# A change to a kernel

A Trainium2 kernel in raw Bass. Each change is traced through the code before it is run; then its result is given, and at the end why.

## The inputs

From the reference program:

~~~python
kernel_name = 'mk_metaformer_d2_conv_nhwc128_r4_13f1d5'
~~~

The reference program's inputs, by name, type and shape:

~~~text
x: float32 [1, 128, 128, 32]
L0_conv_mask: float32 [1, 128, 128]
L0_conv_ln1_w: float32 [32]
L0_conv_ln1_b: float32 [32]
L0_conv_pi_w: float32 [32, 32]
L0_conv_pi_b: float32 [32]
L0_conv_gi_w: float32 [32, 32]
L0_conv_gi_b: float32 [32]
L0_conv_ln2_w: float32 [16]
L0_conv_ln2_b: float32 [16]
L0_conv_po_w: float32 [16, 32]
L0_conv_po_b: float32 [32]
L0_conv_go_w: float32 [16, 32]
L0_conv_go_b: float32 [32]
L0_ffn_W: float32 [32, 32]
L0_ffn_V: float32 [32, 32]
L0_ffn_gamma: float32 [32]
L0_ffn_beta: float32 [32]
L1_conv_mask: float32 [1, 128, 128]
L1_conv_ln_in_w: float32 [32]
L1_conv_ln_in_b: float32 [32]
L1_conv_w_ap: float32 [32, 32]
L1_conv_b_ap: float32 [32]
L1_conv_w_ag: float32 [32, 32]
L1_conv_b_ag: float32 [32]
L1_conv_w_bp: float32 [32, 32]
L1_conv_b_bp: float32 [32]
L1_conv_w_bg: float32 [32, 32]
L1_conv_b_bg: float32 [32]
L1_conv_ln_out_w: float32 [32]
L1_conv_ln_out_b: float32 [32]
L1_conv_w_z: float32 [32, 32]
L1_conv_b_z: float32 [32]
L1_conv_w_g: float32 [32, 32]
L1_conv_b_g: float32 [32]
L1_ffn_router_w: float32 [32, 8]
L1_ffn_router_b: float32 [8]
L1_ffn_expert_w: float32 [8, 32, 32]
L1_ffn_expert_b: float32 [8, 32]
~~~

## The kernel

This version passes the check below. Parts that the changes do not touch are left out, as marked.

~~~python
from contextlib import ExitStack
import concourse.bass as bass
from concourse import mybir
ALU = mybir.AluOpType
ACT = mybir.ActivationFunctionType
AX = mybir.AxisListType
F32 = mybir.dt.float32
BF16 = mybir.dt.bfloat16
I32 = mybir.dt.int32
P = 128
C = 32
D2 = C // 2
S = P // C
TILES = P // S
GROUP = 4
GROUPS = TILES // GROUP
BANK = 512
EXPERTS = 8
CHUNK = 16
NCHUNKS = P * P // CHUNK
EPS_LN = 1e-5
EPS_C = 1e-6
STEPS = 16
POOL_SLOTS = 1
SAME = 2.0 ** -22
RAW = {"A": (0, 64), "C": (64, 192), "G": (192, 224), "Z": (224, 256), "R": (256, 264),
       "E": (264, 520), "W": (520, 552), "V": (552, 584), "gamma": (584, 585), "beta": (585, 586)}
NRAW = 586
RAW_O = (520, 584)
NROW = 584
LN_OF = {"A": 0, "C": 1, "G": 1, "Z": 2, "R": None, "E": None}
def build(nc, a, out):
    ctx = ExitStack()
    with ctx:
        def sb(name, shape, dt=F32):
            return ctx.enter_context(nc.sbuf_tensor(name, shape, dt))
        def sem(name):
            return ctx.enter_context(nc.semaphore(name))
# ... lines 39 to 95 left out
        rows_a = sb("rows_a", [P, 2, S, C], BF16)
        bst = sb("bst", [P, GROUPS, 6])
        mv = sb("mv", [P, 2])
        bn = sb("bn", [P, 12])
# ... lines 100 to 111 left out
        ps = ctx.enter_context(nc.psum_tensor("ps", [P, 8 * BANK], F32))
        def bank(b, n=1):
            return ps[:, b * BANK:(b + n) * BANK]
# ... lines 115 to 157 left out
        y_added = sem("y_added")
        d_logits = sem("d_logits")
        chosen = sem("chosen")
        d_exp = sem("d_exp")
# ... lines 162 to 170 left out
        def chain(eng, ins):
            steps[0] += 1
            ins.then_inc(dve_step, 1)
            eng.wait_ge(dve_step, steps[0])
        class Norm:
            def __init__(self, name, chans, scale, eps):
                self.chans, self.scale, self.eps = chans, scale, eps
                self.meaned = sem(name + "_meaned")
                self.centred = sem(name + "_centred")
                self.squared = sem(name + "_squared")
                self.varied = sem(name + "_varied")
                self.rooted = sem(name + "_rooted")
                self.done = sem(name + "_done")
        QUARTERS = 4
        QT = P // QUARTERS
        def tok(t, q, chans):
            v = t.rearrange("p (j c) -> p j c", c=chans)
            return v[:, q * QT:(q + 1) * QT, :]
        def bcast(v, n):
            return v.unsqueeze(2).to_broadcast([P, v.shape[1], n])
        def norm_dve(dve, nm, src, ready):
            cbuf = centred[:, 0:P * nm.chans]
            sbuf = squares[:, 0:P * nm.chans]
            def second(q):
                dve.wait_ge(nm.squared, q + 1)
                dve.tensor_reduce(var[:, q * QT:(q + 1) * QT], tok(sbuf, q, nm.chans), AX.X,
                                  ALU.add).then_inc(nm.varied, 1)
            for q in range(QUARTERS):
                ready(q)
                cols = slice(q * QT, (q + 1) * QT)
# ... lines 201 to 205 left out
            second(1)
            dve.wait_ge(nm.meaned, QUARTERS)
            dve.wait_ge(nm.centred, QUARTERS - 1)
            q = QUARTERS - 1
            dve.tensor_tensor(tok(cbuf, q, nm.chans), src(q), bcast(mean[:, q * QT:(q + 1) * QT], nm.chans),
                              ALU.subtract).then_inc(nm.centred, 1)
            second(2)
            second(3)
            dve.wait_ge(nm.varied, QUARTERS)
            dve.tensor_scalar(sd[:, :], var[:, :], nm.scale / nm.chans, nm.eps, ALU.mult,
                              ALU.add).then_inc(nm.varied, 1)
# ... lines 217 to 223 left out
        def norm_pool(pool, nm, src):
            cbuf = centred[:, 0:P * nm.chans]
            for q in range(QUARTERS - 1):
                pool.wait_ge(nm.meaned, q + 1)
                pool.tensor_tensor(tok(cbuf, q, nm.chans), src(q),
                                   bcast(mean[:, q * QT:(q + 1) * QT], nm.chans),
                                   ALU.subtract).then_inc(nm.centred, 1)
        def norm_act(act, nm, meanwhile=None):
            n = QT * nm.chans
            for q in range(QUARTERS):
                act.wait_ge(nm.centred, q + 1)
                act.activation(squares[:, q * n:(q + 1) * n], centred[:, q * n:(q + 1) * n],
                               ACT.Square).then_inc(nm.squared, 1)
            if meanwhile:
                meanwhile()
            act.wait_ge(nm.varied, QUARTERS + 1)
            act.activation(var[:, :], sd[:, :], ACT.Sqrt).then_inc(nm.rooted, 1)
        PIECES = ((0, 32), (32, 64), (64, 96), (96, 128))
        LAST = len(PIECES) - 1
        def piece(t, p):
            lo, hi = PIECES[p]
            return t[:, lo:hi]
        def tokens(t, p, chans):
            lo, hi = PIECES[p]
            return t.rearrange("p (j c) -> p j c", c=chans)[:, lo:hi, :]
        def take_mean(dve, nm, src, p, ready, centre=False):
            ready(p)
            chain(dve, dve.tensor_reduce(piece(sums, p), piece(src, p), AX.X, ALU.add))
            dve.tensor_scalar(piece(mean, p), piece(sums, p), 1.0 / nm.chans, None,
                              ALU.mult).then_inc(nm.meaned, 1)
            if centre:
                dve.wait_ge(nm.meaned, p + 1)
                take_centre(dve, nm, src, p)
        def take_centre(eng, nm, src, p):
            eng.tensor_tensor(tokens(centred[:, 0:P * nm.chans], p, nm.chans), piece(src, p),
                              bcast(piece(mean, p), nm.chans), ALU.subtract).then_inc(nm.centred, 1)
        def pool_centre(pool, nm, src, p):
            pool.wait_ge(nm.meaned, p + 1)
            take_centre(pool, nm, src, p)
        def take_square(act, nm, p):
            act.wait_ge(nm.centred, p + 1)
            lo, hi = PIECES[p]
            act.activation(squares[:, lo * nm.chans:hi * nm.chans], centred[:, lo * nm.chans:hi * nm.chans],
                           ACT.Square).then_inc(nm.squared, 1)
        def take_var(dve, nm, p):
            dve.wait_ge(nm.squared, p + 1)
            chain(dve, dve.tensor_reduce(piece(var, p), tokens(squares[:, 0:P * nm.chans], p, nm.chans), AX.X,
                                         ALU.add))
            dve.tensor_scalar(piece(sd, p), piece(var, p), nm.scale / nm.chans, nm.eps, ALU.mult,
                              ALU.add).then_inc(nm.varied, 1)
        def take_root(act, nm, p):
            act.wait_ge(nm.varied, p + 1)
            act.activation(piece(var, p), piece(sd, p), ACT.Sqrt).then_inc(nm.rooted, 1)
        def take_rstd(dve, nm, p):
            dve.wait_ge(nm.rooted, p + 1)
            r2, nw = piece(rstd2, p), piece(newton, p)
            chain(dve, dve.reciprocal(r2, piece(var, p)))
            chain(dve, dve.tensor_tensor(nw, r2, r2, ALU.mult))
            chain(dve, dve.scalar_tensor_tensor(nw, nw, -0.5, piece(sd, p), ALU.mult, ALU.mult))
            dve.scalar_tensor_tensor(piece(rstd, p), nw, 1.5, r2, ALU.add, ALU.mult).then_inc(nm.done, 1)
        def fused_dve(dve, nm, src, ready, scale, gate, centre=False, meanwhile=None, late=None):
            def mean_of(p):
                take_mean(dve, nm, src, p, ready, centre)
            def rstd_of(p):
                take_rstd(dve, nm, p)
                dve.wait_ge(nm.done, p + 1)
# ... lines 290 to 313 left out
            rstd_of(3)
            with dve.Fori(2, GROUPS // 2) as it:
                for b in range(2):
                    scale(2 * it + b, b, False)
                    gate(2 * it + b - 2, b, False)
            if late:
                late()
            gate(GROUPS - 2, 0, False)
            gate(GROUPS - 1, 1, False)
        def fused_pool(pool, nm, src, work):
            for p in range(len(PIECES)):
                pool_centre(pool, nm, src, p)
            with pool.Fori(0, GROUPS // 2) as it:
                work(2 * it, 0, False)
                work(2 * it + 1, 1, False)
        def fused_act(act, nm, copy, gate, meanwhile=None):
# ... lines 330 to 345 left out
            gate(2, 0, False)
            for g in range(4, GROUPS):
                copy(g, g % 2, False)
                gate(g - 1, (g - 1) % 2, False)
            gate(GROUPS - 1, 1, False)
        both = dict(scale=1.0 + EPS_LN, eps=EPS_LN * EPS_C)
        n_a = Norm("na", C, **both)
# ... lines 353 to 357 left out
        def x_q(q):
            return x[:, q * QT:(q + 1) * QT, :]
        prod_t = prod[:, :].rearrange("p (c j) -> p j c", j=P)
        class Proj:
            def __init__(self, name):
                self.scaled = sem(name + "_scaled")
                self.turned = sem(name + "_turned")
                self.copied = sem(name + "_copied")
                self.projected = sem(name + "_projected")
                self.gates = sem(name + "_gates")
                self.masked = sem(name + "_masked")
                self.used = sem(name + "_used")
                self.added = sem(name + "_added")
        p_a, p_o, p_b, p_c, p_z, p_d = (Proj(n) for n in ("pa", "po", "pb", "pc", "pz", "pd"))
        def groups(eng, head, tail, last=True):
            head(0, 0, True)
            head(1, 1, True)
            tail(0, 0, True)
            with eng.Fori(1, GROUPS // 2) as it:
                head(2 * it, 0, False)
                tail(2 * it - 1, 1, False)
                head(2 * it + 1, 1, False)
                tail(2 * it, 0, False)
            tail(GROUPS - 1, 1, False)
        def groups_straight(eng, head, tail):
            for g in range(GROUPS):
                head(g, g % 2, g < 2)
                if g:
                    tail(g - 1, (g - 1) % 2, g - 1 < 2)
            tail(GROUPS - 1, 1, False)
        def groups_ahead(eng, head, tail):
            head(0, 0, True)
            head(1, 1, True)
            for g in (2, 3):
                head(g, g % 2, False)
                tail(g - 2, g % 2, True)
            with eng.Fori(2, GROUPS // 2) as it:
                head(2 * it, 0, False)
                tail(2 * it - 2, 0, False)
                head(2 * it + 1, 1, False)
                tail(2 * it - 1, 1, False)
            tail(GROUPS - 2, 0, False)
            tail(GROUPS - 1, 1, False)
        def nothing(g, s, early):
            pass
        def scale_group(dve, pj, width):
            ntok = 16
            def f(g, s, early):
                if not early:
                    dve.wait_ge(pj.turned, g - 1)
                src = centred[:, 0:P * width].rearrange("p (g t c) -> p g t c", t=ntok, c=width)
                r = rstd[:, :].rearrange("p (g t) -> p g t", t=ntok)
                dst = xn[:, s, :, :].rearrange("p a b -> p (a b)")[:, 0:ntok * width]
                rg = r[:, bass.ds(g, 1), :].rearrange("p a t -> p (a t)")
                dve.tensor_tensor(dst.rearrange("p (t c) -> p t c", c=width),
                                  src[:, bass.ds(g, 1), :, :].rearrange("p a t c -> p (a t) c"),
                                  bcast(rg, width), ALU.mult).then_inc(pj.scaled, 1)
            return f
        def turn_group(pe, pj, tiles=GROUP):
            def f(g, s, early):
                pe.wait_ge(pj.scaled, g + 1)
                if not early:
                    pe.wait_ge(pj.copied, g - 1)
                for t in range(tiles):
                    ins = pe.transpose(bank(s)[:, t * P:(t + 1) * P], xn[:, s, t, :], ident[:, :])
                ins.then_inc(pj.turned, 1)
            return f
        def copy_group(act, pj, tiles=GROUP):
            def f(g, s, early):
                act.wait_ge(pj.turned, g + 1)
                if not early:
                    act.wait_ge(pj.projected, g - 1)
                act.activation(xt[:, s, 0:tiles, :].rearrange("p a b -> p (a b)"),
                               bank(s)[:, 0:tiles * P], ACT.Copy).then_inc(pj.copied, 1)
            return f
        def row(v):
            return v.rearrange("(a n) -> a n", a=1)
        def col(v):
            return v.rearrange("(n a) -> n a", a=1)
        def weights_a():
            return [(lnv[:, 0:1], col(a["L0_conv_ln1_w"])),
                    (raw[0:C, 0:C], a["L0_conv_pi_w"]),
                    (raw[0:C, C:2 * C], a["L0_conv_gi_w"]),
                    (lnv[:, 1:2], col(a["L0_conv_ln1_b"])),
                    (raw[C:C + 1, 0:C], row(a["L0_conv_pi_b"])),
                    (raw[C:C + 1, C:2 * C], row(a["L0_conv_gi_b"]))]
# ... lines 444 to 467 left out
        def _(sp):
            def load_x(q):
                sp.dma_start(x_q(q), a["x"][0, :, q * QT:(q + 1) * QT, :]).then_inc(ld_x[q], 16)
            load_x(0)
            load_x(1)
            for dst, src in weights_a()[3:]:
                sp.dma_start(dst, src).then_inc(ld_a, 16)
            load_x(2)
            load_x(3)
            sp.dma_start(mask_a[:, :], a["L0_conv_mask"][0]).then_inc(ld_m, 16)
            for dst, src in weights():
                sp.dma_start(dst, src).then_inc(ld_w, 16)
            sp.dma_start(mask_c[:, :], a["L1_conv_mask"][0]).then_inc(ld_mc, 16)
            for g in range(GROUPS):
                sp.wait_ge(p_d.added, 4 * (g + 1))
                sp.dma_start(out[0, :, 16 * g:16 * g + 16, :], x[:, 16 * g:16 * g + 16, :]).then_inc(stored, 16)
            sp.wait_ge(stored, 16 * GROUPS)
        def split_rows(eng, chained, lo, hi):
            c = slice(lo, hi)
            chained(eng, eng.tensor_copy(b_hi[:, c], b_full[:, c]))
            chained(eng, eng.tensor_tensor(b_rest[:, c], b_full[:, c], b_hi[:, c], ALU.subtract))
            chained(eng, eng.tensor_copy(b_mid[:, c], b_rest[:, c]))
            chained(eng, eng.tensor_tensor(b_rest2[:, c], b_rest[:, c], b_mid[:, c], ALU.subtract))
            chained(eng, eng.tensor_copy(rows[0:1, c], b_hi[0:1, c]))
            chained(eng, eng.tensor_copy(rows[32:33, c], b_mid[32:33, c]))
            chained(eng, eng.tensor_copy(rows[64:65, c], b_rest2[64:65, c]))
        def block_diag(eng, dst, src, blk, nb, cols):
            return eng.tensor_tensor(dst, src.unsqueeze(1).to_broadcast([P, nb, cols]),
                                     blk[:, :].unsqueeze(2).to_broadcast([P, nb, cols]), ALU.mult)
        @block.gpsimd
        def _(pool):
            psteps = [0]
            def then(eng, ins):
                psteps[0] += 1
                ins.then_inc(pool_step, 1)
                eng.wait_ge(pool_step, psteps[0])
            def select(t, w, op, fill, base, mult, pattern):
                v = t[:, :].rearrange("p (a b) -> p a b", b=w) if w else t[:, :]
                return pool.affine_select(out=v, in_=v, compare_op=op, fill=fill, base=base,
                                          pattern=pattern, channel_multiplier=mult)
# ... lines 508 to 523 left out
            def mask_gated(pj, msk, chans, per):
                def f(g, s, early):
                    n = 16 // per
                    for h in range(per):
                        pool.wait_ge(pj.used, per * g + h + 1)
                        m = msk[:, :].rearrange("p (g k) -> p g k", k=n)[:, bass.ds(per * g + h, 1), :]
                        v = gated[:, 0:chans, :].rearrange("p o (g k) -> p g o k", k=n)
                        v = v[:, bass.ds(per * g + h, 1), :, :].rearrange("p a o k -> p (a o) k")
                        pool.tensor_tensor(v, v, m.to_broadcast([P, chans, n]), ALU.mult).then_inc(pj.masked, 1)
                return f
# ... lines 534 to 541 left out
            def add_out(pj):
                def f(g, s, early):
                    pool.wait_ge(pj.used, g + 1)
                    v = x[:, :, :].rearrange("p (g t) c -> p g (t c)", t=16)[:, bass.ds(g, 1), :]
                    v = v.rearrange("p a n -> p (a n)")
                    pool.tensor_tensor(v, v, sg[:, s, :], ALU.add).then_inc(pj.added, 1)
                return f
            def mask_and_add(g, s, early):
                pool.wait_ge(p_o.used, g + 1)
                m = mask_a[:, :].rearrange("p (g t) -> p g t", t=16)[:, bass.ds(g, 1), :]
                v = sg[:, s, :].rearrange("p (t o) -> p t o", o=C)
                pool.tensor_tensor(v, v, bcast(m.rearrange("p a t -> p (a t)"), C),
                                   ALU.mult).then_inc(p_o.masked, 1)
                pool.wait_ge(p_o.masked, g + 1)
                add_out(p_o)(g, s, early)
            with pool.Fori(0, GROUPS // 2) as it:
                mask_and_add(2 * it, 0, False)
                mask_and_add(2 * it + 1, 1, False)
# ... lines 560 to 571 left out
            def scale_d(p):
                pool.wait_ge(n_d.done, p + 1)
                lo, hi = PIECES[p]
                for g in range(lo // 16, hi // 16):
                    scale_group(pool, p_d, C)(g, g % 2, g < 2)
# ... lines 577 to 582 left out
            def reduce_experts(u, s):
# ... lines 584 to 598 left out
                pool.tensor_tensor(v, v, m[:, :, 0, :], ALU.add).then_inc(p_d.added, 1)
            with pool.Fori(0, TILES // 2) as it:
                reduce_experts(2 * it, 0)
                reduce_experts(2 * it + 1, 1)
        def flat(t, J):
            return t[:, bass.ds(J, 1), :].rearrange("p a i -> p (a i)") if not isinstance(J, int) else t[:, J, :]
        def sweep_pe(pe, stepped, state, base):
            def summed(st, k, b):
                return bank(2 + 2 * st + b)[:, 0:P]
            def step(st, k, b):
                J = CHUNK * st + k
                pe.matmul(summed(st, k, b), w_bs[:, :], flat(x_cm, J), start=True, stop=False,
                          skip_group_check=True)
                pe.wait_ge(state[st], base + k)
                pe.matmul(summed(st, k, b), v_t[:, :], flat(y_cm, J - 1), start=False, stop=True,
                          skip_group_check=True).then_inc(stepped[st], 1)
# ... lines 615 to 631 left out
        def sweep_act(act, stepped, state, base):
            for k in range(CHUNK):
                for st in range(2):
                    act.wait_ge(stepped[st], base + k + 1)
                    act.activation(y_cm[:, CHUNK * st + k, :], bank(2 + 2 * st + k % 2)[:, 0:P],
                                   ACT.Sigmoid, bias=bn[:, 9:10]).then_inc(state[st], 1)
        def keep_ends(dve, signal):
            dve.tensor_copy(ends[:, 1:P + 1], y_cm[:, 2 * CHUNK - 1, :])
            dve.tensor_copy(ends[:, P + 1:2 * P + 1], y_cm[:, CHUNK - 1, :]).then_inc(signal, 1)
        def logits_at(q):
            return 0 if isinstance(q, int) and q == 0 else QUARTERS - q
        @block.tensor
        def _(pe):
            def repeat(dst, src, lhs, signal=None):
                ins = pe.matmul(dst, lhs, src, start=True, stop=True, skip_group_check=True)
                if signal:
                    ins.then_inc(signal, 1)
# ... lines 649 to 654 left out
            def bias_into(b, key, start=True):
                lo, hi = RAW_O if key == "O" else RAW[key]
                r = rows[:, lo:hi]
                n = hi - lo
# ... lines 659 to 663 left out
                elif key in ("O", "C"):
# ... lines 665 to 667 left out
                    pe.matmul(b.rearrange("p (h s o) -> p h s o", h=2, s=k), ones_b[:, :], v, start=True,
                              stop=False, skip_group_check=True)
                else:
                    k = BANK // n
                    pe.matmul(b.rearrange("p (k o) -> p k o", k=k), ones_b[:, :],
                              r.unsqueeze(1).to_broadcast([P, k, n]), start=True, stop=False,
                              skip_group_check=True)
            def project(pj, key, mms, per, used_gap):
                def f(g, s, early):
                    pe.wait_ge(pj.copied, g + 1)
                    if not early:
                        pe.wait_ge(pj.used, g - 1)
                    if s == 1 and key == "O":
                        pe.wait_ge(n_o.centred, len(PIECES))
                    for h in range(2):
# ... lines 683 to 691 left out
            pe.wait_ge(w_scaled, 1)
            pe.wait_ge(p_a.copied, GROUPS)
            repeat(bank(6), raw_s[:, 0:BANK], rep32[:, :])
            repeat(bank(7)[:, 0:NRAW - BANK], raw_s[:, BANK:NRAW], rep32[:, :])
            repeat(bank(7)[:, NRAW - BANK:NRAW - BANK + 2 * C], raw_os[:, :], rep16[:, :])
            repeat(bank(7)[:, 256:256 + 2 * C], raw_o[:, :], lhs_b[0:D2 + 1, 3, :])
            for key in ("C", "G", "Z", "R", "E"):
                lo, hi = RAW[key]
                ln = LN_OF[key]
                repeat(bank(0)[:, lo - 64:hi - 64], raw[:, lo:hi], lhs_b[:, 4 if ln is None else ln, :],
                       w_repeated if key == "E" else None)
            pe.wait_ge(p_a.masked, GROUPS)
            for q in range(4):
                if q == 3:
# ... lines 706 to 727 left out
            def wx(g, s, early):
                pe.wait_ge(p_b.copied, g + 1)
                if not early:
                    pe.wait_ge(p_b.used, g - 1)
                v = x_cm.rearrange("p (g t) i -> p g (t i)", t=GROUP)[:, bass.ds(g, 1), :]
                pe.matmul(bank(2 + s), w_bt[:, :], v.rearrange("p a n -> p (a n)"), start=True,
                          stop=True).then_inc(p_b.projected, 1)
# ... lines 735 to 746 left out
            def turn_y(g):
                for t in range(GROUP):
                    ins = pe.transpose(bank(g)[:, t * P:(t + 1) * P], y_cm[:, GROUP * g + t, :], ident[:, :])
                return ins
# ... lines 751 to 756 left out
            for g in (3, 4, 5, 7):
                turn_y(g).then_inc(y_turn, 1)
            pe.wait_ge(flag_set, 1)
            again = pe.value_load(flag_i[0:1, 0:1], min_val=0, max_val=1)
            with pe.If(again > 0):
                with pe.Fori(0, NCHUNKS - 2) as n:
                    pe.wait_ge(ends_again, n + 1)
                    sweep_pe(pe, r_step, r_state, n * CHUNK)
                for st in range(2):
                    pe.wait_ge(r_state[st], (NCHUNKS - 2) * CHUNK)
                for g in (0, 1, 2, 3, 4, 5, 7):
                    turn_y(g).then_inc(y_again, 1)
            turn_y(6).then_inc(y_turn, 1)
            pe.wait_ge(rest_built, 1)
            def project_c(g, s, early):
                pe.wait_ge(p_c.copied, g + 1)
                bias_into(bank(6 + s), "G")
                for t in range(GROUP):
                    ins = pe.matmul(bank(6 + s)[:, t * P:(t + 1) * P], xt[:, s, t, :],
                                    w_g[:, :, :].rearrange("p s c -> p (s c)"), start=False,
                                    stop=(t == 3), skip_group_check=True)
                ins.then_inc(gate_ready, 1)
                for h in range(2):
                    if not (early and s == 0):
                        pe.wait_ge(p_c.used, 2 * g + h - 1)
                    for t in range(2):
                        b = bank(2 + 2 * h + t)
                        bias_into(b, "C")
                        ins = pe.matmul(b, xt[:, s, 2 * h + t, :],
                                        w_c[:, :, :, :].rearrange("p h s c -> p (h s c)"),
                                        start=False, stop=True, skip_group_check=True)
                    ins.then_inc(halves, 1)
            groups(pe, turn_group(pe, p_c), project_c)
            pe.wait_ge(p_c.masked, 2 * GROUPS)
            def c_products(q):
                b = bank(4 + q % 2)
                pe.wait_ge(f_copy_a, q + 1)
                pe.wait_ge(f_copy_v, q + 1)
                if q >= 2:
                    pe.wait_ge(f_kept, q - 1)
                for t in range(4):
                    ins = pe.matmul(b[:, t * P:(t + 1) * P], gated_t[:, 4 * q + t, :],
                                    gated_t[:, C + 4 * q + t, :], start=True, stop=True, skip_group_check=True)
                ins.then_inc(f_prod, 1)
            for q in range(8):
                if q >= 2:
                    pe.wait_ge(f_copy_a, q - 1)
                    pe.wait_ge(f_copy_v, q - 1)
                for t in range(4):
                    pe.transpose(bank(q % 2)[:, t * P:(t + 1) * P], gated[:, 4 * q + t, :], ident[:, :])
                for t in range(4):
                    ins = pe.transpose(bank(2 + q % 2)[:, t * P:(t + 1) * P], gated[:, C + 4 * q + t, :],
                                       ident[:, :])
                ins.then_inc(f_turn, 1)
                if q:
                    c_products(q - 1)
            c_products(7)
            def project_z(g, s, early):
                pe.wait_ge(p_z.copied, g + 1)
                if not early:
                    pe.wait_ge(p_z.used, g - 1)
                bias_into(bank(2 + s), "Z")
                for t in range(GROUP):
                    ins = pe.matmul(bank(2 + s)[:, t * P:(t + 1) * P], xt[:, s, t, :],
                                    w_z[:, :, :].rearrange("p s c -> p (s c)"), start=False,
                                    stop=(t == 3), skip_group_check=True)
                ins.then_inc(p_z.projected, 1)
            groups(pe, turn_group(pe, p_z), project_z)
            pe.wait_ge(p_z.used, GROUPS)
            for b in range(2):
                bias_into(bank(2 + b), "R")
            def router(g):
                pe.wait_ge(p_d.copied, g + 1)
                if g == GROUPS - 2:
                    pe.wait_ge(chosen, 2)
                for t in range(GROUP):
                    u = GROUP * g + t
                    n = S * EXPERTS
                    at = logits_at(g // 2) * QT * EXPERTS + u % (TILES // QUARTERS) * n
                    ins = pe.matmul(bank(2, 2)[:, at:at + n], xd[:, u, :],
                                    w_r[:, :, :].rearrange("p s e -> p (s e)"), start=False, stop=True,
                                    skip_group_check=True)
                if g % 2:
                    ins.then_inc(d_logits, 1)
            turn = turn_group(pe, p_d)
            for g in range(GROUPS):
                turn(g, g % 2, g < 2)
                if g:
                    router(g - 1)
            router(GROUPS - 1)
            for u in range(TILES):
                s = u % 2
                if u >= 2:
                    pe.wait_ge(weighed, u - 1)
                for h in range(2):
                    b = bank(4 + 2 * s + h)
                    bias_into(b, "E")
                    ins = pe.matmul(b, xd[:, u, :],
                                    w_e[:, :, :].rearrange("p s n -> p (s n)")[:, h * BANK:(h + 1) * BANK],
                                    start=False, stop=True, skip_group_check=True)
                ins.then_inc(p_d.projected, 1)
        @block.scalar
        def _(act):
            for dst, src in weights_a()[:3]:
                act.dma_start(dst, src).then_inc(ld_a, 16)
            def gates(pj, nbank):
                def f(g, s, early):
                    act.wait_ge(pj.projected, g + 1)
                    if not early:
                        act.wait_ge(gates_free[pj], g - 1)
                    v = bank(2 + 2 * s, 2).rearrange("p (t h n) -> p t h n", h=2, n=nbank)[:, :, 1, :]
                    act.activation(sg[:, s, :].rearrange("p (t n) -> p t n", n=nbank), v,
                                   ACT.Sigmoid).then_inc(pj.gates, 1)
                return f
            gates_free = {p_a: p_a.used, p_o: p_o.added}
            fused_act(act, n_a, copy_group(act, p_a), gates(p_a, P))
            def keep_weights():
                act.wait_ge(w_repeated, 1)
                act.activation(rep_w[:, :], bank(6, 2)[:, 0:NRAW + 2 * C], ACT.Copy)
                act.activation(b_full[:, 520:584], bank(7)[:, 256:320], ACT.Copy)
                act.activation(b_full[:, 64:520], bank(0)[:, 0:456], ACT.Copy).then_inc(w_kept, 1)
            keep_weights()
            for n, q in enumerate((0, 2)):
                act.wait_ge(e_turn, q + 1)
                act.activation(gated_t[:, 4 * q:4 * q + 4, :].rearrange("p a b -> p (a b)"),
                               bank(q + 1), ACT.Copy).then_inc(e_copy_a, 1)
            fused_act(act, n_o, copy_group(act, p_o, 2), gates(p_o, 2 * P))
            def keep_wv():
                act.wait_ge(wv_turned, 1)
                act.activation(w_bt[:, :], bank(6)[:, 0:P], ACT.Copy)
                act.activation(v_t[:, :], bank(6)[:, P:2 * P], ACT.Copy)
                act.activation(v_next[:, C:P], bank(6)[:, P:2 * P - C], ACT.Copy)
                act.activation(v_wrap[P - C:P, 0:C], bank(6)[P - C:P, 2 * P - C:2 * P],
                               ACT.Copy).then_inc(wv_kept, 1)
            norm_act(act, n_b, keep_wv)
            def copy_b(g, s, early):
                act.wait_ge(p_b.turned, g + 1)
                v = x_cm.rearrange("p (g t) i -> p g (t i)", t=GROUP)[:, bass.ds(g, 1), :]
                act.activation(v.rearrange("p a n -> p (a n)"), bank(s), ACT.Copy).then_inc(p_b.copied, 1)
            groups_straight(act, copy_b, nothing)
            act.wait_ge(bn_var, 1)
            act.activation(bn[:, 4:5], bn[:, 3:4], ACT.Sqrt).then_inc(bn_act, 1)
            act.wait_ge(bn_done, 1)
            sweep_act(act, s_step, s_state, 0)
            act.wait_ge(ends_kept, 1)
            sweep_act(act, s_step, s_state, CHUNK)
            act.wait_ge(flag_set, 1)
            again = act.value_load(flag_i[0:1, 0:1], min_val=0, max_val=1)
            with act.If(again > 0):
                with act.Fori(0, NCHUNKS - 2) as n:
                    act.wait_ge(ends_again, n + 1)
                    sweep_act(act, r_step, r_state, n * CHUNK)
            def copy_c(g, s, early):
                act.wait_ge(p_c.turned, g + 1)
                if not early:
                    act.wait_ge(halves, 2 * g - 2)
                act.activation(xt[:, s, :, :].rearrange("p a b -> p (a b)"), bank(s),
                               ACT.Copy).then_inc(p_c.copied, 1)
            def gates_c(g, s, early):
                act.wait_ge(gate_ready, g + 1)
                v = out_gate[:, :, :].rearrange("p (g t) c -> p g (t c)", t=16)[:, bass.ds(g, 1), :]
                act.activation(v.rearrange("p a n -> p (a n)"), bank(6 + s), ACT.Sigmoid)\
                   .then_inc(gate_kept, 1)
                for h in range(2):
                    act.wait_ge(halves, 2 * g + h + 1)
                    if not (early and s == 0):
                        act.wait_ge(p_c.used, 2 * g + h - 1)
                    v = bank(2 + 2 * h, 2).rearrange("p (t h n) -> p t h n", h=2, n=2 * P)[:, :, 0, :]
                    act.activation(sg[:, h, :].rearrange("p (t n) -> p t n", n=2 * P), v,
                                   ACT.Sigmoid).then_inc(p_c.gates, 1)
            fused_act(act, n_c, copy_c, gates_c)
            def keep(q):
                act.wait_ge(f_prod, q + 1)
                act.activation(prod[:, 4 * P * q:4 * P * (q + 1)], bank(4 + q % 2),
                               ACT.Copy).then_inc(f_kept, 1)
            for q in range(8):
                act.wait_ge(f_turn, q + 1)
                act.activation(gated_t[:, 4 * q:4 * q + 4, :].rearrange("p a b -> p (a b)"), bank(q % 2),
                               ACT.Copy).then_inc(f_copy_a, 1)
                if q:
                    keep(q - 1)
            keep(7)
            fused_act(act, n_z, copy_group(act, p_z), nothing)
            def copy_d(g, s, early):
                act.wait_ge(p_d.turned, g + 1)
                v = xd.rearrange("p (g t) i -> p g (t i)", t=GROUP)[:, bass.ds(g, 1), :]
                act.activation(v.rearrange("p a n -> p (a n)"), bank(s), ACT.Copy).then_inc(p_d.copied, 1)
            take_square(act, n_d, 0)
            take_square(act, n_d, 1)
            def exp_d(q):
                act.wait_ge(chosen, STEPS * q + 2)
                act.activation(pr[:, q * QT:(q + 1) * QT, :], lg[:, q * QT:(q + 1) * QT, :],
                               ACT.Exp).then_inc(d_exp, 1)
# ... lines 950 to 962 left out
            copy_d(7, 1, False)
            for q in range(1, QUARTERS):
                exp_d(q)
        @block.vector
        def _(dve):
# ... lines 968 to 975 left out
            def ln_weights(lo, hi, n):
                dve.tensor_copy(lhs_b[0:C, n, :], lnv[:, 2 * n + 1:2 * n + 2].to_broadcast([C, P]))
                return dve.tensor_scalar(raw_s[:, lo:hi], raw[0:C, lo:hi], lnv[:, 2 * n:2 * n + 1], None,
                                         ALU.mult)
            def x_ready(p):
                dve.wait_ge(ld_x[PIECES[p][0] // QT], 16)
                if p == 1:
                    dve.wait_ge(ld_a, 16 * len(weights_a()))
                    ln_weights(0, 64, 0).then_inc(a_scaled, 1)
            def build_a():
                dve.wait_ge(a_repeated, 2)
                dve.wait_ge(consts, 1)
                for h in range(2):
                    block_diag(dve, w_a[:, h, :, :], bank(6)[:, C * h:C * (h + 1)], blk4, S, C)
                dve.tensor_scalar(avg4[:, :], bank(7)[:, 0:P], 1.0 / S, None, ALU.mult)
                chain(dve, dve.tensor_copy(b_full[:, 0:64], bank(6)[:, 64:128]))
                split_rows(dve, chain, 0, 64)
                dve.tensor_copy(rows_a[:, :, :, :], rows[:, 0:64].rearrange("p (h o) -> p h o", h=2)
                                .unsqueeze(2).to_broadcast([P, 2, S, C])).then_inc(a_built, 1)
            def gate_a(g, s, early):
                dve.wait_ge(p_a.gates, g + 1)
                v = bank(2 + 2 * s, 2).rearrange("p (u h s o) -> p u h s o", u=4, h=2, s=S)[:, :, 0, :, :]
                o = gated[:, 0:C, :].rearrange("p o (g k) -> p g k o", k=16)[:, bass.ds(g, 1), :, :]
                o = o.rearrange("p a (u s) o -> p (a u) s o", s=S)
                dve.tensor_tensor(o, v, sg[:, s, :].rearrange("p (u s o) -> p u s o", u=4, s=S),
                                  ALU.mult).then_inc(p_a.used, 1)
            def scale_rest():
                dve.wait_ge(ld_w, 16 * len(weights()))
                dve.tensor_copy(raw_s[:, 256:NRAW], raw[0:C, 256:NRAW])
                dve.tensor_copy(lhs_b[0:D2, 3, :], lnv[0:D2, 7:8].to_broadcast([D2, P]))
                dve.tensor_scalar(raw_os[:, :], raw_o[0:D2, :], lnv[0:D2, 6:7], None, ALU.mult)
                ln_weights(64, 224, 1)
                ln_weights(224, 256, 2).then_inc(w_scaled, 1)
# ... lines 1009 to 1016 left out
            def gate_o(g, s, early):
                dve.wait_ge(p_o.gates, g + 1)
                v = bank(2 + 2 * s, 2).rearrange("p (u h n) -> p u h n", u=2, h=2)[:, :, 0, :]
                w = sg[:, s, :].rearrange("p (u n) -> p u n", u=2)
                dve.tensor_tensor(w, v, w, ALU.mult).then_inc(p_o.used, 1)
            fused_dve(dve, n_o, t_view, lambda p: None, scale_group(dve, p_o, D2), gate_o, centre=True)
            def x_added(q):
                dve.wait_ge(p_o.added, 2 * (q + 1))
            norm_dve(dve, n_b, x_q, x_added)
            def scale_b(g, s, early):
                if not early:
                    dve.wait_ge(p_b.turned, g - 1)
                src = centred[:, :].rearrange("p (s g t c) -> p g s t c", s=S, t=GROUP, c=C)
                r = rstd[:, :].rearrange("p (s g t) -> p g s t", s=S, t=GROUP)
                src = src[:, bass.ds(g, 1), :, :, :].rearrange("p a s t c -> p (a s) t c")
                r = r[:, bass.ds(g, 1), :, :].rearrange("p a s t -> p (a s) t")
                dve.tensor_tensor(xn[:, s, :, :].rearrange("p t (s c) -> p s t c", s=S), src,
                                  r.unsqueeze(3).to_broadcast([P, S, GROUP, C]), ALU.mult)\
                   .then_inc(p_b.scaled, 1)
            def stats_b(g, s, early):
                dve.wait_ge(p_b.projected, g + 1)
                dve.bn_stats(bst[:, bass.ds(g, 1), :].rearrange("p a n -> p (a n)"), bank(2 + s)).then_inc(p_b.used, 1)
            groups_ahead(dve, scale_b, stats_b)
            dve.wait_ge(w_kept, 1)
            dve.wait_ge(p_b.used, GROUPS)
            dve.bn_aggr(mv[:, :], bst[:, :, :].rearrange("p g n -> p (g n)")).then_inc(bn_dve, 1)
            dve.wait_ge(bn_pe, 1)
# ... lines 1044 to 1057 left out
            dve.tensor_tensor(bn[:, 9:10], rep_w[:, 585:586], bn[:, 10:11], ALU.subtract).then_inc(bn_done, 1)
            dve.wait_ge(bn_pe, 3)
            dve.tensor_copy(w_bs[:, :], bank(4)[:, 0:P]).then_inc(bn_dve, 1)
            for st in range(2):
                dve.wait_ge(s_state[st], CHUNK)
            keep_ends(dve, ends_kept)
            for st in range(2):
                dve.wait_ge(s_state[st], 2 * CHUNK)
            dve.tensor_tensor(dif[:, 0:P], y_cm[:, 2 * CHUNK - 1, :], ends[:, 1:P + 1], ALU.subtract)
            chain(dve, dve.tensor_tensor(dif[:, P:2 * P], y_cm[:, CHUNK - 1, :], ends[:, P + 1:2 * P + 1],
                                         ALU.subtract))
            dve.tensor_reduce(dmax[:, :], dif[:, :], AX.X, ALU.max, apply_absolute_value=True)\
               .then_inc(ends_kept, 1)
            dve.wait_ge(flag_turned, 1)
            chain(dve, dve.tensor_reduce(flag[:, 0:1], bank(6)[0:1, 0:P], AX.X, ALU.max))
            chain(dve, dve.tensor_scalar(flag[:, 1:2], flag[:, 0:1], SAME, None, ALU.is_gt))
            dve.tensor_copy(flag_i[:, :], flag[:, 1:2]).then_inc(flag_set, 1)
            dve.wait_ge(flag_set, 1)
            again = dve.value_load(flag_i[0:1, 0:1], min_val=0, max_val=1)
            with dve.If(again > 0):
                keep_ends(dve, ends_again)
                with dve.Fori(1, NCHUNKS - 2) as n:
                    for st in range(2):
                        dve.wait_ge(r_state[st], n * CHUNK)
                    keep_ends(dve, ends_again)
                dve.wait_ge(y_again, GROUPS - 1)
            def add_y(q):
                dve.wait_ge(y_turn, GROUPS)
                v = ps[:, :].rearrange("p (k s c) -> p s k c", s=S, c=C)[:, q, :, :]
                dve.tensor_tensor(x_q(q), x_q(q), v, ALU.add).then_inc(y_added, 1)
                dve.wait_ge(y_added, q + 1)
            def y_ready(p):
                if p < 2:
                    add_y(p)
            def gate_c(g, s, early):
                for h in range(2):
                    dve.wait_ge(p_c.gates, 2 * g + h + 1)
                    v = bank(2 + 2 * h, 2).rearrange("p (u h s o) -> p u h s o", u=2, h=2, s=S)[:, :, 1, :, :]
                    o = gated[:, :, :].rearrange("p o (g k) -> p g k o", k=8)[:, bass.ds(2 * g + h, 1), :, :]
                    o = o.rearrange("p a (u s) o -> p (a u) s o", s=S)
                    dve.tensor_tensor(o, v, sg[:, h, :].rearrange("p (u s o) -> p u s o", u=2, s=S),
                                      ALU.mult).then_inc(p_c.used, 1)
            fused_dve(dve, n_c, x, y_ready, scale_group(dve, p_c, C), gate_c,
                      meanwhile=lambda: (add_y(2), add_y(3)))
            for q in range(8):
                dve.wait_ge(f_turn, q + 1)
                dve.tensor_copy(gated_t[:, C + 4 * q:C + 4 * q + 4, :].rearrange("p a b -> p (a b)"),
                                bank(2 + q % 2)).then_inc(f_copy_v, 1)
            def gate_z(g, s, early):
                dve.wait_ge(p_z.projected, g + 1)
                if not early:
                    dve.wait_ge(p_z.added, g - 1)
                v = out_gate[:, :, :].rearrange("p (g t) c -> p g (t c)", t=16)[:, bass.ds(g, 1), :]
                dve.tensor_tensor(sg[:, s, :], bank(2 + s), v.rearrange("p a n -> p (a n)"),
                                  ALU.mult).then_inc(p_z.used, 1)
            fused_dve(dve, n_z, prod_t, lambda p: dve.wait_ge(f_kept, 8), scale_group(dve, p_z, C), gate_z)
            def z_added(p):
                dve.wait_ge(p_z.added, PIECES[p][1] // 16)
            def mean_d(p):
                take_mean(dve, n_d, x, p, z_added)
            mean_d(0)
            mean_d(1)
            take_var(dve, n_d, 0)
            take_var(dve, n_d, 1)
            take_rstd(dve, n_d, 0)
            mean_d(2)
            take_rstd(dve, n_d, 1)
            mean_d(3)
            take_var(dve, n_d, 2)
            take_rstd(dve, n_d, 2)
            take_var(dve, n_d, 3)
            take_rstd(dve, n_d, 3)
            def choose(q, n):
                def of(t):
                    return t.rearrange("p (q j) e -> p q j e", q=QUARTERS)[:, bass.ds(q, 1), :, :]\
                        .rearrange("p a j e -> p (a j) e")
                def small(m):
                    return red[:, m, :].rearrange("p (q j) -> p q j", q=QUARTERS)[:, bass.ds(q, 1), :]\
                        .rearrange("p a j -> p (a j)")
                def each(m):
                    return bcast(small(m), EXPERTS)
                logits = bank(2, 2).rearrange("p (q j e) -> p q j e", q=QUARTERS, e=EXPERTS)\
                    [:, bass.ds(logits_at(q), 1), :, :].rearrange("p a j e -> p (a j) e")
                ranks = rank[:, :].unsqueeze(1).to_broadcast([P, QT, EXPERTS])
                if n == 0:
                    dve.wait_ge(d_logits, q + 1)
                else:
                    dve.wait_ge(chosen, STEPS * q + n)
                if n == 5:
                    dve.wait_ge(d_exp, q + 1)
                if n == 0:
                    ins = dve.tensor_reduce(small(0), logits, AX.X, ALU.max)
                elif n == 1:
                    ins = dve.tensor_tensor(of(lg), logits, each(0), ALU.subtract)
                elif n == 2:
                    ins = dve.scalar_tensor_tensor(of(eq), of(lg), 0.0, ranks, ALU.is_equal, ALU.mult)
                elif n == 3:
                    ins = dve.tensor_reduce(small(1), of(eq), AX.X, ALU.max)
                elif n == 4:
                    ins = dve.tensor_tensor(of(sel1), of(eq), each(1), ALU.is_equal)
                elif n == 5:
                    ins = dve.scalar_tensor_tensor(of(lg), of(sel1), -2.0, of(pr), ALU.mult, ALU.add)
                elif n == 6:
                    ins = dve.tensor_reduce(small(2), of(lg), AX.X, ALU.max)
                elif n == 7:
                    ins = dve.tensor_tensor(of(eq), of(lg), each(2), ALU.is_equal)
                elif n == 8:
                    ins = dve.tensor_tensor(of(eq), of(eq), ranks, ALU.mult)
                elif n == 9:
                    ins = dve.tensor_reduce(small(3), of(eq), AX.X, ALU.max)
                elif n == 10:
                    ins = dve.tensor_tensor(of(sel2), of(eq), each(3), ALU.is_equal)
                elif n == 11:
                    ins = dve.tensor_scalar(small(4), small(2), 1.0, None, ALU.add)
                elif n == 12:
                    ins = dve.reciprocal(small(5), small(4))
                elif n == 13:
                    ins = dve.tensor_tensor(of(sel2), of(sel2), of(pr), ALU.mult)
                elif n == 14:
                    ins = dve.tensor_tensor(of(sel1), of(sel1), of(sel2), ALU.add)
                else:
                    ins = dve.tensor_tensor(of(wgt), of(sel1), each(5), ALU.mult)
                ins.then_inc(chosen, 1)
            def weigh(u, s, early):
                dve.wait_ge(p_d.projected, u + 1)
                if not early:
                    dve.wait_ge(p_d.added, u - 1)
                w = wgt[:, :, :].rearrange("p (u s) e -> p u (s e)", s=S)[:, bass.ds(u, 1), :]
                w = w.rearrange("p a n -> p (a n)")
                dve.tensor_tensor(mixed[:, s, :, :, :].rearrange("p s e c -> p (s e) c"),
                                  bank(4 + 2 * s, 2).rearrange("p (n c) -> p n c", c=C),
                                  w.unsqueeze(2).to_broadcast([P, S * EXPERTS, C]), ALU.mult)\
                   .then_inc(weighed, 1)
            def first_sum(u, s):
                dve.wait_ge(weighed, u + 1)
                m = mixed[:, s, 0:S - POOL_SLOTS, :, :]
                h = EXPERTS // 2
                dve.tensor_tensor(m[:, :, 0:h, :], m[:, :, 0:h, :], m[:, :, h:EXPERTS, :],
                                  ALU.add).then_inc(p_d.used, 1)
            def weigh_quarter(q, first, last):
                for v in range(TILES // QUARTERS):
                    u = TILES // QUARTERS * q + v
                    weigh(u, v % 2, first and v < 2)
                    if not last:
                        choose(q + 1, 2 * v)
                    first_sum(u, v % 2)
                    if not last:
                        choose(q + 1, 2 * v + 1)
            for n in range(STEPS):
                choose(0, n)
            dve.wait_ge(chosen, STEPS)
            weigh_quarter(0, True, False)
            with dve.Fori(1, QUARTERS - 1) as q:
                dve.wait_ge(chosen, STEPS * q + STEPS)
                weigh_quarter(q, False, False)
            dve.wait_ge(chosen, STEPS * QUARTERS)
            weigh_quarter(QUARTERS - 1, False, True)
_INS = ["x", "L0_conv_mask", "L0_conv_ln1_w", "L0_conv_ln1_b", "L0_conv_pi_w", "L0_conv_pi_b", "L0_conv_gi_w",
        "L0_conv_gi_b", "L0_conv_ln2_w", "L0_conv_ln2_b", "L0_conv_po_w", "L0_conv_po_b", "L0_conv_go_w",
        "L0_conv_go_b", "L0_ffn_W", "L0_ffn_V", "L0_ffn_gamma", "L0_ffn_beta", "L1_conv_mask", "L1_conv_ln_in_w",
        "L1_conv_ln_in_b", "L1_conv_w_ap", "L1_conv_b_ap", "L1_conv_w_ag", "L1_conv_b_ag", "L1_conv_w_bp",
        "L1_conv_b_bp", "L1_conv_w_bg", "L1_conv_b_bg", "L1_conv_ln_out_w", "L1_conv_ln_out_b", "L1_conv_w_z",
        "L1_conv_b_z", "L1_conv_w_g", "L1_conv_b_g", "L1_ffn_router_w", "L1_ffn_router_b", "L1_ffn_expert_w",
        "L1_ffn_expert_b"]
def kernel(**inputs):
    import numpy as _np
    import concourse.bacc as _bacc
    from concourse import mybir as _mybir
    from concourse.bass_utils import run_bass_kernel_spmd as _run
    nc = _bacc.Bacc("TRN2", target_bir_lowering=False, num_devices=1)
    arrays, args = {}, {}
    for name in _INS:
        v = _np.ascontiguousarray(inputs[name])
        arrays[f"in_{name}_dram"] = v
        args[name] = nc.dram_tensor(f"in_{name}_dram", v.shape, _mybir.dt.from_np(v.dtype),
                                    kind="ExternalInput").ap()
    out = nc.dram_tensor("out_0_dram", (1, P, P, C), _mybir.dt.float32, kind="ExternalOutput").ap()
# ... lines 1235 to 1238 left out
~~~

## The check

Each version is built for the chip and then run in the instruction-level simulator with its race detector on. The run must end, and the outputs must be finite and agree with the reference within bounds. A version can fail by a data race, a semaphore race, a deadlock, NaN or inf, wrong values, a read of memory that it has not written, or a refusal by the build. The simulator fills memory that was never written with NaN and refuses most reads of bytes that still belong to an earlier tile.

## Change 1, to the kernel above

~~~diff
--- before.py
+++ after.py
@@ -839,12 +839,7 @@
                 if g % 2:
                     ins.then_inc(d_logits, 1)
             turn = turn_group(pe, p_d)
-            for g in range(GROUPS):
-                turn(g, g % 2, g < 2)
-                if g:
-                    router(g - 1)
-            router(GROUPS - 1)
-            for u in range(TILES):
+            def experts(u):
                 s = u % 2
                 if u >= 2:
                     pe.wait_ge(weighed, u - 1)
@@ -855,6 +850,16 @@
                                     w_e[:, :, :].rearrange("p s n -> p (s n)")[:, h * BANK:(h + 1) * BANK],
                                     start=False, stop=True, skip_group_check=True)
                 ins.then_inc(p_d.projected, 1)
+            for g in range(GROUPS):
+                turn(g, g % 2, g < 2)
+                if g:
+                    router(g - 1)
+                if g == GROUPS // 2:
+                    experts(0)
+                    experts(1)
+            router(GROUPS - 1)
+            for u in range(2, TILES):
+                experts(u)
         @block.scalar
         def _(act):
             for dst, src in weights_a()[:3]:
~~~

### Trace

1. Hunk 1 removes the plain turn/router loop and turns the expert loop head into `def experts(u)`. Its body is unchanged: banks 4 to 7, `xd`, `w_e`, `weighed`, `p_d.projected`. Hunk 2 restores the turn/router loop, adds `experts(0)` and `experts(1)` at `g == GROUPS // 2`, and runs the rest over `range(2, TILES)`. No buffer, shape or operand changes; only PE order does.

2. Sizes: C=32, S=4, TILES=32, GROUPS=8. The new PE order is: turn0; turn1, router0; turn2, router1 (`d_logits`=1); turn3, router2; turn4, router3 (`d_logits`=2); experts 0 and 1 (`p_d.projected`=2); turn5, router4; turn6, router5 (3); turn7, router6; router7 (4); experts 2 to 31.

3. Are the early experts' inputs present? `xd[:, 0, :]` and `xd[:, 1, :]` come from `copy_d(0)`, and router(0) already did `pe.wait_ge(p_d.copied, g + 1)` with g=0. The builder of `w_e` is in omitted lines. The printed PE code has `pe.wait_ge(rest_built, 1)` far earlier, but what that covers is not printed, and `bias_into` is only partly visible. No finding rests on these.

4. Are banks 4 to 7 free? `keep(q)` on ACT reads banks 4 and 5. `n_z` on DVE starts behind `dve.wait_ge(f_kept, 8)`, and PE passes `pe.wait_ge(p_z.used, GROUPS)` before the routers, so those reads are done. Banks 6 and 7 were read by `gates_c`, earlier on ACT than the gates that lead to `pe.wait_ge(p_c.masked, 2 * GROUPS)`. The turns use banks 0 and 1, the routers 2 and 3. Disjoint.

5. Do the counts of `weighed` and `p_d.projected` still fit? experts(u) still increments in order u=0..31, and u=2 waits `weighed` at 1. Experts 0 and 1 wait for nothing from DVE, so no cycle comes from them. Router6 waits `chosen` at 2, which needs only `d_logits` at 1. These counts close.

6. What does an early `p_d.projected` release on DVE? `weigh(0, ...)` waits `p_d.projected` at 1. Before, that increment followed router7, so everything after weigh(0) came after all logits writes. Now it follows router3 only. Next on DVE is `choose(1, 0)`, which waits `d_logits` at 2, reached by router3, and then reads logits quarter 1.

7. Which bank is that? `logits_at(1)` = 3, so columns 768 to 1023 of `bank(2, 2)`: bank 3, upper half. Routers 4 and 5 write quarter 2: `logits_at(2)` = 2, columns 512 to 767, bank 3, lower half. Bytes differ, but bank and all four quadrants are the same. The Trainium skill's PSUM page states that a TensorE write and a VectorE read of one bank and quadrant together collide even at disjoint columns.

8. Does something else order router4 and router5 before `choose(1, 0)`? `choose(0, 5)` waits `d_exp` at 1. `exp_d(0)` lies in omitted ACT lines, but before the printed `copy_d(7, 1, False)`. The latest copy that can precede it there is copy 6, needing `p_d.turned` at 7, that is turn6. Turn6 precedes router5 on PE, so even that chain could order router4 only. Router5's first signal is `d_logits`=3, and neither `choose(1, 0)` nor `choose(1, 1)` waits for 3.

9. Does PE wait the other way? The only guard is `if g == GROUPS - 2: pe.wait_ge(chosen, 2)`, at router6, protecting bank 2 from the quarter 0 reads. Router5 needs `p_d.copied` at 6 and no `chosen` value. So the pair stays unordered both ways. Sixteen choose steps may usually let router5 finish first, but that is timing rather than a wait.

10. Ranking: the lost ordering on bank 3, `choose(1, 0)` and `choose(1, 1)` against router5 (possibly router4 too), is the one fault found. Values would likely agree if timing is kind, since the bytes are disjoint. The forecast is a race report of the PSUM bank conflict kind; a pass remains possible only if the detector judges by observed overlap.

Verdict before the run: it fails with a data race (chance of passing: 15 in 100).

### Result

The version failed with a data race.

~~~text
PsumBankConflict: PSUM bank conflict (core 0): DVE READ(ps) and the earlier PE WRITE(ps) both use PSUM bank 3, partitions 0-31, and nothing orders them: the earlier instruction is PE instruction #746 and engine DVE is only synchronized with PE instructions through #734.
Prior Instruction I-1821 :  PE Matmult out=[dt.float32@ps_set+1760:[[4096, 128], [1, 32]]] in=[dt.float32@w_r_set:[[32, 128], [1, 32]], dt.float32@gated_set+2944:[[8192, 128], [1, 128]]] start_tensor_calc=False stop_tensor_calc=True tile_size=(128, 128) tile_position=(0, 0)  update:S[d_logits]++1
Current Instruction I-3574 : DVE TensorReduce wait:S[d_logits]>=2 out=[dt.float32@red_set+32:[[1024, 128], [1, 32]]] in=[dt.float32@ps_set+1792:[[4096, 128], [8, 32], [1, 8]]] op=AluOpType.max axis=AxisListType.X  update:S[chosen]++1
~~~

## Trying a fix

Steps 7 to 9 found this fault. PE #746 is router5's last matmul, u=23, writing `ps` from 1760; I-3574 is `choose(1, 0)`, reading from 1792. DVE is synchronized only through PE #734. Quarter 1 must wait for `d_logits` at 3, which covers router4 and `choose(1, 1)` too.

~~~diff
--- before.py
+++ after.py
@@ -1146,5 +1146,5 @@
                 ranks = rank[:, :].unsqueeze(1).to_broadcast([P, QT, EXPERTS])
                 if n == 0:
-                    dve.wait_ge(d_logits, q + 1)
+                    dve.wait_ge(d_logits, 3 if isinstance(q, int) and q == 1 else q + 1)
                 else:
                     dve.wait_ge(chosen, STEPS * q + n)
~~~

Router5 raises `d_logits` to 3, so both bank 3 reads of quarter 1 follow every router write there. Router5 waits on no `weighed` count and precedes router6, whose `chosen` wait needs only quarter 0, so no cycle shows. Quarters 2 and 3 keep their waits in the `Fori`. The main risk is that `weigh(0)` still writes `mixed` earlier than before, and left-out lines may let that buffer share bytes with one still in use. Chance of passing: 83 in 100.

The patched version passed the check.

The run confirms that a count of 3 on `d_logits` orders the quarter 1 reads behind router5, and the forecast risk over `mixed` did not show; the patched version was not run on a chip. The patch cures the fault and keeps both early experts. It gives up the overlap of those reads with routers 4 and 5, and, because `choose(1, 0)` comes before `first_sum(0)` in DVE's order, that of the DVE work behind it too. The same wait before `weigh_quarter(0, True, False)` would also serve, but would hold `weigh(0)` back.

## Why change 1 failed

In the passing kernel expert 0 followed router(7), so the `p_d.projected` wait in `weigh(0)` covered every logits write. The Trainium skill's TensorE page says matmuls complete in program order.

The rule comes from the message and the PSUM page: two engines on one bank and quadrant at once collide even at disjoint columns. A chip would be harmed if the accesses overlapped, with an error and wrong reads; not run.

The trace in hindsight. The forecast was right. Steps 6 to 9 decided it, and they hold. Step 8 rested partly on left-out ACT lines, and its copy 6 was an upper limit rather than a reading. The message settles the doubt for router(5). The count that the patched version waits for covers router(4) too. Step 10's remaining doubt, a detector that judges by observed overlap, is closed by "nothing orders them".

To carry over. When PE work is moved earlier, find the waits that its increment satisfies and check which other accesses of that engine those waits used to cover. In PSUM, compare reads and writes by bank and quadrant, because disjoint columns do not prevent a collision.
